# A change to a kernel

A Trainium2 kernel in raw Bass. Each change is traced through the code before it is run; then its result is given, and at the end why.

## The inputs

The reference program's inputs, by name, type and shape:

~~~text
L0_attn_x: float32 [2, 1024, 256]
L0_attn_norm_w: float32 [256]
L0_attn_norm_b: float32 [256]
L0_attn_x_proj_w: float32 [256, 256]
L0_attn_dt_proj_w: float32 [256, 128]
L0_attn_dt_proj_b: float32 [256]
L0_attn_A_log: float32 [256, 64]
L0_attn_D_param: float32 [256]
L0_attn_out_proj_w: float32 [256, 256]
L0_ffn_gate_w: float32 [64, 256]
L0_ffn_gate_bias: float32 [64]
L0_ffn_w_up_shared: float32 [256, 512]
L0_ffn_w_down_shared: float32 [512, 256]
L0_ffn_w1_experts: float32 [64, 256, 128]
L0_ffn_w2_experts: float32 [64, 128, 256]
~~~

## The kernel

This version passes the check below. Parts that the changes do not touch are left out, as marked.

~~~python
import numpy as np
import concourse.bass as bass
from concourse import mybir
from contextlib import ExitStack
P = 128
T = 2048
NBATCH = 2
L = T // NBATCH
D = 256
N = 64
RANK = 128
PERIOD = 64
EXPERTS, TOPK, GROUPS, TOPG = 64, 6, 8, 4
INTER, SHARED = 128, 512
SCALE = 2.5
EPS = 1e-5
BIG = 1e30
TT = T // P
BLK = 8
CH = D // BLK
PAIRS = CH // 2
SL = NBATCH * PAIRS
GRP = 8
NFILL = 4
MOE_SLOTS = [s for s in range(SL) if s % 4 != 3]
MPI = len(MOE_SLOTS)
NMT = MPI * (BLK - 1)
NXT = NMT + 1
assert NMT >= (T * TOPK + EXPERTS * (P - 1)) // P
PARTS = 3
PLOAD = 16 * (2 * PARTS + 1)
RING = 12
def state_space_and_experts(nc, x, xprojT, dtT, vecs, A_l, outT, gateT, gbias, w_up, w_down, w1, w2, out):
    f32, bf16 = mybir.dt.float32, mybir.dt.bfloat16
    i32, u32 = mybir.dt.int32, mybir.dt.uint32
    ALU, ACT, AX = mybir.AluOpType, mybir.ActivationFunctionType, mybir.AxisListType
    ctx = ExitStack()
    with ctx:
        def sb(name, shape, dt=f32):
            return ctx.enter_context(nc.sbuf_tensor(name, shape, dt))
        def sem(name):
            return ctx.enter_context(nc.semaphore(name))
        parts_d = nc.dram_tensor("parts_d", (2, PARTS, D + CH, T), bf16, kind="Internal").ap()
        xg_d = nc.dram_tensor("xg_d", (NXT * P, D), f32, kind="Internal").ap()
        yg_d = nc.dram_tensor("yg_d", (NMT * P, D), f32, kind="Internal").ap()
        ys_d = nc.dram_tensor("ys_d", (D, NBATCH, L), f32, kind="Internal").ap()
        map_d = nc.dram_tensor("map_d", (2 * P, 1), u32, kind="Internal").ap()
        X = sb("X", [P, TT, D])
        XN = sb("XN", [P, TT, D])
# ... lines 50 to 56 left out
        Acur = sb("Acur", [P, NBATCH, PAIRS])
        B2 = sb("B2", [P, T])
        CB = sb("CB", [P, NBATCH, PERIOD, 32])
        H = sb("H", [P, 2 * GRP, L])
        U = sb("U", [P, 4, L])
        GS = sb("GS", [P, 2, L])
        PD = sb("PD", [PARTS * CH, NBATCH, L], bf16)
        PG = sb("PG", [PARTS * CH, NBATCH, L], bf16)
        sel = sb("sel", [PARTS * CH, PAIRS, P], bf16)
        YS = sb("YS", [P, 2, 512])
        XG = sb("XG", [P, 2, D])
        W1 = sb("W1", [P, 2, 2, INTER])
        W2 = sb("W2", [P, 2, D])
        XT = sb("XT", [P, 2, P])
        RL = sb("RL", [P, P])
        AS = sb("AS", [P, P])
        YO = sb("YO", [P, 2, D])
        ps = ctx.enter_context(nc.psum_tensor("ps", [P, 8, 512], f32))
# ... lines 75 to 95 left out
        OH = H[:, 4:10, :]
# ... lines 97 to 115 left out
        wend_in = sem("wend_in")
# ... lines 117 to 149 left out
        dt_bcast = sem("dt_bcast")
        g_bcast = sem("g_bcast")
        a_ready = sem("a_ready")
        g_dve = sem("g_dve")
        g_act = sem("g_act")
        gs_ready = sem("gs_ready")
        u_pool = sem("u_pool")
        scan_done = sem("scan_done")
# ... lines 158 to 160 left out
        moe_xT = sem("moe_xT")
        moe_L1 = sem("moe_L1")
# ... lines 163 to 176 left out
        s_parts = [sem(f"parts_loaded{b}") for b in range(2)]
        s_ys = [sem(f"y_stored{b}") for b in range(2)]
        s_mx = [sem(f"moe_loaded{b}") for b in range(2)]
        s_mo = [sem(f"moe_stored{b}") for b in range(2)]
        s_yT = sem("yT_loaded")
        s_g = [sem(f"rows_gathered{b}") for b in range(RING)]
        s_os = [sem(f"out_stored{b}") for b in range(2)]
        def row(n):
            return H[:, 8 + (n % RING) // 4, (n % 4) * D:(n % 4 + 1) * D]
        def at_least_0(value):
            return max(value, 0) if isinstance(value, int) else value
        block = ctx.enter_context(nc.Block())
        JOBS = ([("xnT", q, "act") for q in range(8)] + [("xn2T", q, "dve") for q in range(8)]
                + [("logit", q, "act") for q in range(2)] + [("B", q, "dve") for q in range(4)]
                + [("dpre", q, "act") for q in range(4)] + [("dt", q, "dve") for q in range(8)]
                + [("C", q, "dve") for q in range(2)]
                + [("prefix", q, "dve") for q in range(4)])
        JN = {(k, q): n for n, (k, q, _) in enumerate(JOBS)}
        STORED = [0, 6, 12, 24]
        def evac_no(n):
            return sum(1 for _, _, c in JOBS[:n + 1] if c == JOBS[n][2])
        @block.sync
        def _(sp):
# ... lines 200 to 224 left out
            sp.wait_ge(parts_stored, 16 * (24 + 12))
            def load_parts(block_no, b):
                sp.dma_start(Acur[:, b, :], Aneg[:, bass.ds(block_no * PAIRS, PAIRS)]).then_inc(s_parts[b], 16)
                for kind, dst in ((0, PD), (1, PG)):
                    for a in range(PARTS):
                        sp.dma_start(dst[a * CH:(a + 1) * CH, b, :],
                                     parts_d[kind, a, bass.ds(block_no * CH, CH), b * L:(b + 1) * L])\
                            .then_inc(s_parts[b], 16)
            sp.wait_ge(aneg_ready, 2)
            load_parts(0, 0)
# ... lines 235 to 241 left out
            sp.wait_ge(map_loaded, 16)
            def load_expert(m, par):
                e = sp.value_load(emap[0:1, bass.ds(m, 1)], min_val=0, max_val=EXPERTS - 1)
                sp.dma_start(XG[:, par, :], xg_d[bass.ds(m * P, P), :]).then_inc(s_mx[par], 16)
                sp.dma_start(W1[:, par, :, :],
                             w1[bass.ds(e, 1)].rearrange("e (k p) i -> p (e k) i", p=P)).then_inc(s_mx[par], 16)
                sp.dma_start(W2[:, par, :],
                             w2[bass.ds(e, 1)].rearrange("e p n -> (e p) n")).then_inc(s_mx[par], 16)
            def store_fill(F, blk, s, f):
                G = F // NFILL if isinstance(F, int) else None
                par = f % 2
                sp.wait_ge(y_evac, F + 1)
                b, half = (s // PAIRS), (s // GRP) % 2
                for d2 in range(2):
                    dst = ys_d.rearrange("(k w g q) b (f j x) -> k w b f q j g x", k=BLK, w=2, q=2, f=NFILL, j=4)
                    dst = dst[bass.ds(blk, 1), half, b, f, d2].rearrange("k j g x -> (k j) g x")
                    src = YS[d2:96 + d2 + 1:32, par, :].rearrange("j (g x) -> j g x", g=GRP)
                    sp.dma_start(dst, src).then_inc(s_ys[par], 16)
            def body(it, moe):
                sp.wait_ge(g_bcast, it * SL)
                sp.wait_ge(a_ready, it * SL)
                load_parts(it, 1)
                for s in range(SL):
                    if s == PAIRS:
                        sp.wait_ge(g_bcast, it * SL + PAIRS)
                        sp.wait_ge(a_ready, it * SL + PAIRS)
                        load_parts(it + 1, 0)
                    if s in MOE_SLOTS and moe:
                        j = MOE_SLOTS.index(s)
                        m = (it - 1) * MPI + j
                        sp.wait_ge(moe_L2, m)
                        load_expert(m + 1, (j + 1) % 2)
                    if s % 2 == 1:
                        f = (s % GRP) // 2
                        F = (it * 4 + s // GRP - 1) * NFILL + f
                        if not (isinstance(F, int) and F < 0):
                            ps_, pblk = ((s - GRP), it) if s >= GRP else (s - GRP + SL, it - 1)
                            store_fill(F, pblk, ps_, f)
                    if s in MOE_SLOTS and moe:
                        sp.wait_ge(moe_out, m + 1)
                        sp.dma_start(yg_d[bass.ds(m * P, P), :], YO[:, j % 2, :]).then_inc(s_mo[j % 2], 16)
            body(0, False)
            sp.wait_ge(scattered, 16 * TT * TOPK)
            load_expert(0, 0)
            with sp.Fori(1, BLK) as it:
                body(it, True)
            for f in range(NFILL):
                store_fill((BLK * 4 - 1) * NFILL + f, BLK - 1, SL - GRP, f)
            sp.wait_ge(scan_done, BLK * SL)
            sp.dma_start(wup, w_up.rearrange("(k p) m -> p k m", p=P)).then_inc(wend_in, 16)
            sp.dma_start(wdn, w_down.rearrange("(k p) m -> p k m", p=P)).then_inc(wend_in, 16)
            sp.dma_start(wo, outT).then_inc(wend_in, 16)
            for par in range(2):
                sp.wait_ge(s_ys[par], 2 * 16 * (BLK * 4 * NFILL // 2))
            for h in range(2):
                sp.dma_start(H[:, 4 + 2 * h:6 + 2 * h, :],
# ... lines 298 to 301 left out
            for par in range(2):
                sp.wait_ge(s_os[par], 16 * TT // 2)
                sp.wait_ge(s_mo[par], 16 * NMT // 2)
                sp.wait_ge(s_mx[par], at_least_0(48 * (NMT // 2 + (1 - par))))
            sp.wait_ge(s_parts[0], PLOAD * (BLK + 1))
        @block.gpsimd
        def _(pool):
            nc.gpsimd.memset(CB[:, :, :, :], 0.0).then_inc(zero_set, 1)
            nc.gpsimd.memset(ident[:, :], 0.0).then_inc(pchain, 1)
            nc.gpsimd.memset(sel[:, :, :], 0.0).then_inc(pchain, 1)
            pool.wait_ge(pchain, 1)
            nc.gpsimd.affine_select(out=ident[:, :], in_=ident[:, :], compare_op=ALU.not_equal, fill=1.0,
                                    base=0, pattern=[[-1, P]], channel_multiplier=1).then_inc(consts, 1)
            pool.wait_ge(pchain, 2)
            for a in range(PARTS):
                pool.wait_ge(consts, a + 1)
                v = sel[a * CH:(a + 1) * CH, :, :].rearrange("p j (h n) -> p j h n", h=2)
                nc.gpsimd.affine_select(out=v, in_=v, compare_op=ALU.not_equal, fill=1.0, base=0,
                                        pattern=[[-2, PAIRS], [-1, 2], [0, N]], channel_multiplier=1)\
                    .then_inc(consts, 1)
            pool.wait_ge(consts, 4)
            pool.wait_ge(parts_stored, 16 * (24 + 12))
            pool.wait_ge(dt_ready_p, 8)
            nc.gpsimd.memset(tri, 1.0).then_inc(pchain, 1)
            nc.gpsimd.memset(ltri, 1.0).then_inc(pchain, 1)
            nc.gpsimd.memset(onesb, 1.0).then_inc(consts, 1)
            nc.gpsimd.memset(U[:, 0, 0:1], 0.0).then_inc(u_pool, 2)
            nc.gpsimd.iota(iota_e, pattern=[[1, EXPERTS]], base=0, channel_multiplier=0,
                           allow_small_or_imprecise_dtypes=True).then_inc(consts, 1)
            nc.gpsimd.iota(small[:, 800:802], pattern=[[P, 2]], base=0, channel_multiplier=1,
                           allow_small_or_imprecise_dtypes=True).then_inc(consts, 1)
            pool.wait_ge(pchain, 4)
            tv = tri.rearrange("p (g h) -> p g h", g=GROUPS)
            nc.gpsimd.affine_select(out=tv, in_=tv, compare_op=ALU.is_gt, fill=0.0, base=0,
                                    pattern=[[1, GROUPS], [-1, GROUPS]], channel_multiplier=0)\
                .then_inc(consts, 1)
            nc.gpsimd.affine_select(out=ltri, in_=ltri, compare_op=ALU.is_gt, fill=0.0, base=0,
                                    pattern=[[1, P]], channel_multiplier=-1).then_inc(consts, 1)
            def scatter(k, t):
                pool.indirect_dma_start(xg_d, bass.IndirectOffsetOnAxis(ap=slot[:, k, t:t + 1].bitcast(u32), axis=0),
                                        XN[:, t, :], None).then_inc(scattered, 16)
            def body(it, moe):
                for s in range(SL):
                    i = it * SL + s
                    if not moe:
                        for q in range(3):
                            scatter((3 * s + q) // TT, (3 * s + q) % TT)
                    elif s % 2 == 0:
                        v = (it - 1) * (SL // 2) + s // 2
                        pool.wait_ge(gs_ready, v + 1)
                        pool.wait_ge(scan_done, at_least_0(i - 3))
                        nc.gpsimd.tensor_tensor(U[:, s % 4, :], GS[:, (s // 2) % 2, :],
                                                B2[:, (s // PAIRS) * L:(s // PAIRS + 1) * L], ALU.mult)\
                            .then_inc(u_pool, 1)
            pool.wait_ge(slots_ready, 1)
            pool.wait_ge(zeros_stored, 16 * ((NXT + 7) // 8))
            body(0, False)
            with pool.Fori(1, BLK) as it:
                body(it, True)
            for par in range(2):
                pool.wait_ge(s_mo[par], 16 * NMT // 2)
            pool.wait_ge(y_filled, BLK * 4 * NFILL)
            for t in range(TT):
                for k in range(TOPK):
                    n = t * TOPK + k
                    pool.wait_ge(comb, at_least_0(n - RING + 1))
                    pool.indirect_dma_start(row(n), None, yg_d,
                                            bass.IndirectOffsetOnAxis(ap=slot[:, k, t:t + 1].bitcast(u32), axis=0))\
                        .then_inc(s_g[n % RING], 16)
        @block.scalar
        def _(act):
            for ln in range(2):
                act.wait_ge(stats_ready, ln + 1)
                nc.scalar.activation(rstd[:, :], rtmp[:, 0, :], ACT.Sqrt).then_inc(sqrt_ready, 1)
            for q in range(8):
                act.wait_ge(job_done, JN["xnT", q] + 1)
                h, g4 = q % 2, q // 2
                nc.scalar.copy(xnT[:, h, 512 * g4:512 * g4 + 512], ps[:, JN["xnT", q] % 8, :])\
                    .then_inc(act_evac, 1)
            for q in range(2):
                n = JN["logit", q]
                act.wait_ge(job_done, n + 1)
                nc.scalar.activation(U[:, 2, q * 512:(q + 1) * 512], ps[:, n % 8, :], ACT.Exp, scale=-1.0)\
                    .then_inc(act_evac, 1)
            act.wait_ge(w_in, 80)
            nc.scalar.activation(Aneg[:, 0:P], Aneg[:, 0:P], ACT.Exp).then_inc(a_exp, 1)
            for q in range(4):
                n = JN["dpre", q]
                act.wait_ge(job_done, n + 1)
                nc.scalar.copy(dpre[:, 512 * q:512 * q + 512], ps[:, n % 8, :]).then_inc(act_evac, 1)
            for q in range(4):
                act.wait_ge(z_ready, q + 1)
                nc.scalar.activation(e_t, e_t, ACT.Exp).then_inc(e_ready, 1)
                act.wait_ge(e_ready, 2 * q + 1)
                nc.scalar.activation(l_t, e_t, ACT.Ln, bias=1.0).then_inc(e_ready, 1)
                for kind in range(2):
                    act.wait_ge(dt_ready_p, 2 * q + kind + 1)
                    act.wait_ge(parts_stored, 16 * STORED[q])
                    nc.scalar.copy(prt3[:, 2 * kind, :], dtg[:, kind, :]).then_inc(part1_ready, 1)
                for kind in range(2):
                    act.wait_ge(part2_ready, 2 * q + kind + 1)
                    nc.scalar.copy(prt3[:, 2 * kind + 1, :], res[:, kind, :]).then_inc(part1_ready, 1)
            act.wait_ge(parts_stored, 16 * (24 + 12))
            def body(it, moe):
                for s in range(SL):
                    i = it * SL + s
                    b, pair = s // PAIRS, s % PAIRS
                    if pair == 0:
                        act.wait_ge(s_parts[b], (it + 1) * PLOAD)
                    act.wait_ge(dt_bcast, i + 1)
                    dtp = ps[:, 2 * (s % 2):2 * (s % 2) + 2, :]
                    nc.scalar.activation(dtp, dtp, ACT.Exp, scale=Acur[:, b, pair:pair + 1])\
                        .then_inc(a_ready, 1)
                    if moe and s % 2 == 0:
                        v = (it - 1) * (SL // 2) + s // 2
                        act.wait_ge(g_bcast, i + 1)
                        act.wait_ge(u_pool, v + 1)
                        nc.scalar.copy(GS[:, (s // 2) % 2, :].rearrange("p (a c) -> p a c", a=2), ps[:, 4:6, :])\
                            .then_inc(gs_ready, 1)
                    if moe and s in MOE_SLOTS:
                        m = (it - 1) * MPI + MOE_SLOTS.index(s)
                        act.wait_ge(moe_T, m + 1)
                        nc.scalar.copy(XT[:, :, :].rearrange("p k t -> p (k t)"), ps[:, 7, 0:D])\
                            .then_inc(moe_xT, 1)
                        act.wait_ge(moe_relu, m + 1)
                        act.wait_ge(moe_L2, m)
                        nc.scalar.activation(AS[:, :], RL[:, :], ACT.Square).then_inc(moe_sq, 1)
                    if s % 2 == 1:
                        f = (s % GRP) // 2
                        evac_fill((it * 4 + s // GRP - 1) * NFILL + f, f)
            def evac_fill(F, f):
                if isinstance(F, int) and F < 0:
                    return
                act.wait_ge(y_filled, F + 1)
                act.wait_ge(s_ys[f % 2], at_least_0(32 * (F // 2) if isinstance(F, int) else (F - f % 2) * 16))
                nc.scalar.copy(YS[:, f % 2, :], ps[:, 6, :]).then_inc(y_evac, 1)
            body(0, False)
            with act.Fori(1, BLK) as it:
                body(it, True)
            for f in range(NFILL):
                evac_fill((BLK * 4 - 1) * NFILL + f, f)
            for q in range(4):
                for it_ in range(4):
                    n = 4 * q + it_
                    act.wait_ge(up_mm, n + 1)
                    act.wait_ge(up_sq, at_least_0(n - 1))
                    nc.scalar.activation(U[:, n % 2, 0:512], ps[:, n % 2, :], ACT.Relu).then_inc(up_relu, 1)
        @block.vector
        def _(dve):
            count = [0]
            def link(ins):
                count[0] += 1
                ins.then_inc(chain, 1)
                dve.wait_ge(chain, count[0])
            V = nc.vector
            def layernorm(src, dst, ln):
                for k in range(TT):
                    if ln == 0 and k == 0:
# ... lines 460 to 465 left out
                link(ins)
                V.tensor_scalar(rtmp[:, 0, :], mv[:, :, 1], EPS, None, ALU.add).then_inc(stats_ready, 1)
                dve.wait_ge(sqrt_ready, ln + 1)
                link(V.reciprocal(rstd[:, :], rstd[:, :]))
# ... lines 470 to 481 left out
            for q in range(8):
# ... lines 483 to 485 left out
                V.tensor_scalar(xn2T[:, h, 512 * g4:512 * g4 + 512], ps[:, n % 8, :], vec[:, h, 0:1], vec[:, h, 1:2],
                                ALU.mult, ALU.add).then_inc(dve_evac, 1)
            for q in range(4):
                n = JN["B", q]
                dve.wait_ge(job_done, n + 1)
                V.tensor_copy(B2[:, 512 * q:512 * q + 512], ps[:, n % 8, :]).then_inc(dve_evac, 1)
            dve.wait_ge(a_exp, 1)
            V.tensor_scalar(Aneg[:, 0:P], Aneg[:, 0:P], -1.0, None, ALU.mult).then_inc(aneg_ready, 1)
            V.memset(Aneg[:, P:], 0.0).then_inc(aneg_ready, 1)
            for q in range(4):
# ... lines 496 to 501 left out
                dve.wait_ge(dve_evac, evac_no(n))
                V.scalar_tensor_tensor(e_t, z_t, -1.0, z_t, ALU.mult, ALU.min).then_inc(z_ready, 1)
                dve.wait_ge(e_ready, 2 * q + 2)
                link(V.tensor_scalar(u_t, e_t, 1.0, None, ALU.add))
# ... lines 506 to 587 left out
            for q in range(4):
                n = JN["prefix", q]
                dve.wait_ge(job_done, n + 1)
                dst = pos if q < 2 else tot
                V.tensor_copy(dst[:, 512 * (q % 2):512 * (q % 2) + 512], ps[:, n % 8, :]).then_inc(dve_evac, 1)
            dve.wait_ge(dve_evac, evac_no(JN["prefix", 3]))
            run = t64(rb)
# ... lines 595 to 620 left out
                .then_inc(slots_ready, 1)
            dve.wait_ge(map_stored, 32)
            dve.wait_ge(slots_ready, 1)
            def product(i, s, u, on_dve):
                b = s // PAIRS
                dve.wait_ge(g_bcast, i + 1)
                V.tensor_tensor(U[:, s % 4, :].rearrange("p (a c) -> p a c", a=2), ps[:, 4:6, :],
                                B2[:, b * L:(b + 1) * L].rearrange("p (a c) -> p a c", a=2), ALU.mult)\
                    .then_inc(g_dve, 1)
            def body(it, moe):
                for s in range(SL):
                    i = it * SL + s
                    G = it * 4 + s // GRP
                    if not moe:
                        nd = i
                    else:
                        nd = SL + (it - 1) * (SL // 2) + s // 2
                    if not moe:
                        product(i, s, None, True)
                    if s % GRP == 0:
                        dve.wait_ge(y_filled, at_least_0((G - 1) * NFILL))
                    if moe and s % 2 == 0:
                        dve.wait_ge(u_pool, at_least_0((it - 1) * (SL // 2) + s // 2 + 3))
                    else:
                        dve.wait_ge(g_dve, nd + 1)
                    dve.wait_ge(a_ready, i + 1)
                    V.tensor_tensor_scan(H[:, (s // GRP % 2) * GRP + s % GRP, :],
                                         ps[:, 2 * (s % 2):2 * (s % 2) + 2, :].rearrange("p a c -> p (a c)"),
                                         U[:, s % 4, :], 0.0, ALU.mult, ALU.add).then_inc(scan_done, 1)
                    if moe and s in MOE_SLOTS:
                        j = MOE_SLOTS.index(s)
                        m = (it - 1) * MPI + j
                        dve.wait_ge(moe_L1, m + 1)
                        dve.wait_ge(moe_sq, m)
                        V.tensor_scalar(RL[:, :], ps[:, 7, 256:384], 0.0, None, ALU.max).then_inc(moe_relu, 1)
                    if moe and s % 2 == 0:
                        product(i + 1, s + 1, None, True)
                    if moe and s in MOE_SLOTS:
                        dve.wait_ge(moe_L2, m + 1)
                        dve.wait_ge(s_mo[j % 2], at_least_0((m - j % 2) * 8))
                        V.tensor_copy(YO[:, j % 2, :], ps[:, 7, 0:D]).then_inc(moe_out, 1)
            body(0, False)
            with dve.Fori(1, BLK) as it:
                body(it, True)
            dve.wait_ge(s_yT, 32)
            for h in range(2):
                for b in range(2):
                    yv = H[:, 4 + 2 * h + b, :].rearrange("p (r c) -> p r c", r=PERIOD)
                    xv = xnT[:, h, b * L:(b + 1) * L].rearrange("p (c r) -> p r c", r=PERIOD)
                    zv = H[:, 12 + 2 * h + b, :].rearrange("p (c r) -> p r c", r=PERIOD)
                    V.scalar_tensor_tensor(zv, xv, vec[:, h, 3:4], yv, ALU.mult, ALU.add).then_inc(z2_ready, 1)
            for q in range(4):
                for i4 in range(4):
                    n = 4 * q + i4
                    dve.wait_ge(up_relu, n + 1)
                    V.tensor_tensor(H[:, i4 // 2, (i4 % 2) * 512:(i4 % 2) * 512 + 512], U[:, n % 2, 0:512],
                                    U[:, n % 2, 0:512], ALU.mult).then_inc(up_sq, 1)
                for t in range(4 * q, 4 * q + 4):
                    for k in range(TOPK):
# ... lines 680 to 683 left out
                        V.scalar_tensor_tensor(X[:, t, :], row(n), wn[:, t, k:k + 1], X[:, t, :], ALU.mult, ALU.add)\
                            .then_inc(comb, 1)
                    dve.wait_ge(comb, TOPK * (t + 1))
                    dve.wait_ge(fin_mm, t + 1)
                    if t < 2:
                        dve.wait_ge(s_mo[t % 2], 16 * NMT // 2)
                    else:
                        dve.wait_ge(s_os[t % 2], 16 * (t // 2))
# ... lines 692 to 694 left out
        def _(pe):
            mm = nc.tensor.matmul
            for n, (kind, q, _) in enumerate(JOBS):
# ... lines 698 to 702 left out
                if kind in ("xnT", "xn2T"):
                    if q == 0:
                        pe.wait_ge(consts, 1)
                        pe.wait_ge(xn_ready, 1 if kind == "xnT" else 2)
                    src = XN if kind == "xnT" else XN2
                    h, g4 = q % 2, q // 2
# ... lines 709 to 744 left out
            pe.wait_ge(act_evac, evac_no(JN["dpre", 3]))
            def y_quarter(F, s, b, qq, last):
                f = F[1]
                hb = H[:, (s // GRP % 2) * GRP:(s // GRP % 2) * GRP + GRP, :]\
                    .rearrange("p g (c r) -> p g c r", r=PERIOD)
                for j in range(4):
                    r = f * 16 + j * 4 + qq
                    o = ps[32 * j:32 * j + 32, 6, :].rearrange("p (g a c) -> p g a c", g=GRP, a=4)[:, :, qq, :]
                    ins = mm(o, CB[:, b, r, :], hb[:, :, :, r], start=True, stop=True)
                if last:
                    ins.then_inc(y_filled, 1)
            def body(it, moe):
                for s in range(SL):
                    i = it * SL + s
                    b, pair = s // PAIRS, s % PAIRS
                    if pair == 0:
                        pe.wait_ge(s_parts[b], (it + 1) * PLOAD)
                    pe.wait_ge(scan_done, at_least_0(i - 1))
                    for c in range(2):
                        ins = mm(ps[:, 2 * (s % 2) + c, :], sel[:, pair, :], PD[:, b, 512 * c:512 * c + 512],
                                 start=True, stop=True)
                    ins.then_inc(dt_bcast, 1)
                    if not moe:
                        pe.wait_ge(g_dve, i)
                    elif s % 2 == 0:
                        pe.wait_ge(g_dve, at_least_0(SL + (it - 1) * (SL // 2) + s // 2))
                    else:
                        pe.wait_ge(gs_ready, at_least_0((it - 1) * (SL // 2) + s // 2 + 1))
                    for c in range(2):
                        ins = mm(ps[:, 4 + c, :], sel[:, pair, :], PG[:, b, 512 * c:512 * c + 512],
                                 start=True, stop=True)
                    ins.then_inc(g_bcast, 1)
                    isM = moe and s in MOE_SLOTS
                    if isM:
                        j = MOE_SLOTS.index(s)
                        m = (it - 1) * MPI + j
                        par = j % 2
                        pe.wait_ge(s_mx[par], at_least_0(((m - par) // 2 + 1) * 48 if isinstance(m, int) else (m - par) * 24 + 48))
                        pe.wait_ge(moe_out, m)
                        for k in range(2):
                            ins = nc.tensor.transpose(ps[:, 7, k * P:(k + 1) * P], XG[:, par, k * P:(k + 1) * P],
                                                      ident[:, :])
                        ins.then_inc(moe_T, 1)
                    Fg = it * 4 + s // GRP - 1
                    has_y = not (isinstance(Fg, int) and Fg < 0)
                    sp_ = (s - GRP) % SL
                    yb, f, hf = sp_ // PAIRS, (s % GRP) // 2, s % 2
                    if has_y and hf == 0:
                        if f == 0:
                            pe.wait_ge(scan_done, (Fg + 1) * GRP)
                        pe.wait_ge(y_evac, Fg * NFILL + f)
                    if has_y:
                        y_quarter((None, f), sp_, yb, 2 * hf, False)
                    if isM:
                        pe.wait_ge(moe_xT, m + 1)
                        for k in range(2):
                            ins = mm(ps[:, 7, 256:384], W1[:, par, k, :], XT[:, k, :], start=(k == 0), stop=(k == 1))
                        ins.then_inc(moe_L1, 1)
                    if has_y:
                        y_quarter((None, f), sp_, yb, 2 * hf + 1, hf == 1)
                    if isM:
                        pe.wait_ge(moe_sq, m + 1)
                        mm(ps[:, 7, 0:D], AS[:, :], W2[:, par, :], start=True, stop=True).then_inc(moe_L2, 1)
            body(0, False)
            with pe.Fori(1, BLK) as it:
                body(it, True)
            for f in range(NFILL):
                if f == 0:
                    pe.wait_ge(scan_done, BLK * SL)
                pe.wait_ge(y_evac, at_least_0((BLK * 4 - 1) * NFILL + f))
                for qq in range(4):
                    y_quarter((None, f), SL - GRP, 1, qq, qq == 3)
            pe.wait_ge(wend_in, 48)
            for q in range(4):
                for i4 in range(4):
                    n = 4 * q + i4
                    pe.wait_ge(up_relu, at_least_0(n - 1))
                    for k in range(2):
                        ins = mm(ps[:, n % 2, :], wup[:, k, i4 * P:(i4 + 1) * P], xnT[:, k, 512 * q:512 * q + 512],
# ... lines 824 to 827 left out
                for t in range(4 * q, 4 * q + 4):
                    pe.wait_ge(out_ready, at_least_0(t - 1))
                    b = t // 8
                    o = ps[:, 2 + t % 2, 0:D]
# ... lines 832 to 838 left out
def kernel(**inputs):
# ... lines 840 to 843 left out
    wp = np.concatenate([wp[:RANK], wp[RANK:RANK + N], wp[RANK:RANK + N], wp[RANK + N:], wp[RANK + N:]])
    def rows(m):
        return m.reshape(2, P, -1).transpose(1, 0, 2)
    arrays = {
# ... lines 848 to 862 left out
    args = [nc.dram_tensor(k, v.shape, mybir.dt.from_np(v.dtype), kind="ExternalInput").ap() for k, v in arrays.items()]
    args.append(nc.dram_tensor("out_dram", (T, D), mybir.dt.float32, kind="ExternalOutput").ap())
# ... lines 865 to 868 left out
~~~

## The check

Each version is built for the chip and then run in the instruction-level simulator with its race detector on. The run must end, and the outputs must be finite and agree with the reference within bounds. A version can fail by a data race, a semaphore race, a deadlock, NaN or inf, wrong values, a read of memory that it has not written, or a refusal by the build. The simulator fills memory that was never written with NaN and refuses most reads of bytes that still belong to an earlier tile. The race detector takes semaphore waits and drains, with what follows from them, as order. Queue order serves between TensorE's matmuls and transposes, except in the row-tile case below; on another engine it does not order a compute instruction's write after an earlier compute instruction's read, whatever the distance. It also counts as data races, when nothing orders them, two engines on one PSUM bank and 32-partition quadrant, reads included; two matmuls from different row tiles of one tiling mode into one bank and quadrant; and two Pool instructions in which different Q7 cores both read or both write the same 16 partitions, the cores being counted from each operand's start partition. A wait on an engine's compute instruction covers its earlier compute instructions. Most reads of SBUF or PSUM bytes last written under another tensor's name are refused, padding included.

## Change 1, to the kernel above

~~~diff
--- before.py
+++ after.py
@@ -22,10 +22,13 @@
 SL = NBATCH * PAIRS
 GRP = 8
 NFILL = 4
-MOE_SLOTS = [s for s in range(SL) if s % 4 != 3]
+PRE = 2
+NPRE = PRE * SL
+MOE_SLOTS = [s for s in range(SL) if s % 8 != 7]
 MPI = len(MOE_SLOTS)
-NMT = MPI * (BLK - 1)
+NMT = MPI * (BLK - PRE)
 NXT = NMT + 1
+DLEAD, GLEAD = 1, 3
 assert NMT >= (T * TOPK + EXPERTS * (P - 1)) // P
 PARTS = 3
 PLOAD = 16 * (2 * PARTS + 1)
@@ -185,6 +188,14 @@
             return H[:, 8 + (n % RING) // 4, (n % 4) * D:(n % 4 + 1) * D]
         def at_least_0(value):
             return max(value, 0) if isinstance(value, int) else value
+        def early(it, c):
+            return isinstance(it, int) and it * SL + c < NPRE
+        def by_vector(it, c):
+            return it * SL + c if early(it, c) else NPRE + (it - PRE) * (SL // 2) + c // 2
+        def by_gpsimd(it, c):
+            return 0 if early(it, c) else (it - PRE) * (SL // 2) + (c + 1) // 2
+        def on_gpsimd(it, c):
+            return not early(it, c) and c % 2 == 0
         block = ctx.enter_context(nc.Block())
         JOBS = ([("xnT", q, "act") for q in range(8)] + [("xn2T", q, "dve") for q in range(8)]
                 + [("logit", q, "act") for q in range(2)] + [("B", q, "dve") for q in range(4)]
@@ -258,17 +269,15 @@
                     src = YS[d2:96 + d2 + 1:32, par, :].rearrange("j (g x) -> j g x", g=GRP)
                     sp.dma_start(dst, src).then_inc(s_ys[par], 16)
             def body(it, moe):
-                sp.wait_ge(g_bcast, it * SL)
-                sp.wait_ge(a_ready, it * SL)
-                load_parts(it, 1)
                 for s in range(SL):
-                    if s == PAIRS:
-                        sp.wait_ge(g_bcast, it * SL + PAIRS)
-                        sp.wait_ge(a_ready, it * SL + PAIRS)
-                        load_parts(it + 1, 0)
+                    if s % PAIRS == 0:
+                        sp.wait_ge(g_bcast, it * SL + s)
+                        sp.wait_ge(dt_bcast, it * SL + s)
+                        sp.wait_ge(a_ready, it * SL + s)
+                        load_parts(it + s // PAIRS, 1 - s // PAIRS)
                     if s in MOE_SLOTS and moe:
                         j = MOE_SLOTS.index(s)
-                        m = (it - 1) * MPI + j
+                        m = (it - PRE) * MPI + j
                         sp.wait_ge(moe_L2, m)
                         load_expert(m + 1, (j + 1) % 2)
                     if s % 2 == 1:
@@ -280,10 +289,11 @@
                     if s in MOE_SLOTS and moe:
                         sp.wait_ge(moe_out, m + 1)
                         sp.dma_start(yg_d[bass.ds(m * P, P), :], YO[:, j % 2, :]).then_inc(s_mo[j % 2], 16)
-            body(0, False)
+            for it in range(PRE):
+                body(it, False)
             sp.wait_ge(scattered, 16 * TT * TOPK)
             load_expert(0, 0)
-            with sp.Fori(1, BLK) as it:
+            with sp.Fori(PRE, BLK) as it:
                 body(it, True)
             for f in range(NFILL):
                 store_fill((BLK * 4 - 1) * NFILL + f, BLK - 1, SL - GRP, f)
@@ -340,24 +350,24 @@
             def scatter(k, t):
                 pool.indirect_dma_start(xg_d, bass.IndirectOffsetOnAxis(ap=slot[:, k, t:t + 1].bitcast(u32), axis=0),
                                         XN[:, t, :], None).then_inc(scattered, 16)
-            def body(it, moe):
+            def body(it):
                 for s in range(SL):
-                    i = it * SL + s
-                    if not moe:
-                        for q in range(3):
-                            scatter((3 * s + q) // TT, (3 * s + q) % TT)
-                    elif s % 2 == 0:
-                        v = (it - 1) * (SL // 2) + s // 2
-                        pool.wait_ge(gs_ready, v + 1)
-                        pool.wait_ge(scan_done, at_least_0(i - 3))
-                        nc.gpsimd.tensor_tensor(U[:, s % 4, :], GS[:, (s // 2) % 2, :],
-                                                B2[:, (s // PAIRS) * L:(s // PAIRS + 1) * L], ALU.mult)\
-                            .then_inc(u_pool, 1)
+                    c = s + GLEAD - 1
+                    if on_gpsimd(it, c):
+                        pool.wait_ge(gs_ready, by_gpsimd(it, c) + 1)
+                        pool.wait_ge(scan_done, it * SL + c - 3)
+                        b = c // PAIRS % NBATCH
+                        nc.gpsimd.tensor_tensor(U[:, c % 4, :], GS[:, c // 2 % 2, :], B2[:, b * L:(b + 1) * L],
+                                                ALU.mult).then_inc(u_pool, 1)
             pool.wait_ge(slots_ready, 1)
             pool.wait_ge(zeros_stored, 16 * ((NXT + 7) // 8))
-            body(0, False)
-            with pool.Fori(1, BLK) as it:
-                body(it, True)
+            for k in range(TOPK):
+                for t in range(TT):
+                    scatter(k, t)
+            for it in range(PRE):
+                body(it)
+            with pool.Fori(PRE, BLK) as it:
+                body(it)
             for par in range(2):
                 pool.wait_ge(s_mo[par], 16 * NMT // 2)
             pool.wait_ge(y_filled, BLK * 4 * NFILL)
@@ -402,30 +412,30 @@
                     act.wait_ge(part2_ready, 2 * q + kind + 1)
                     nc.scalar.copy(prt3[:, 2 * kind + 1, :], res[:, kind, :]).then_inc(part1_ready, 1)
             act.wait_ge(parts_stored, 16 * (24 + 12))
+            def decay(it, c):
+                b, pair = c // PAIRS % NBATCH, c % PAIRS
+                if pair == 0:
+                    act.wait_ge(s_parts[b], (it + c // SL + 1) * PLOAD)
+                act.wait_ge(dt_bcast, it * SL + c + 1)
+                dtp = ps[:, 2 * (c % 2):2 * (c % 2) + 2, :]
+                nc.scalar.activation(dtp, dtp, ACT.Exp, scale=Acur[:, b, pair:pair + 1]).then_inc(a_ready, 1)
             def body(it, moe):
                 for s in range(SL):
-                    i = it * SL + s
-                    b, pair = s // PAIRS, s % PAIRS
-                    if pair == 0:
-                        act.wait_ge(s_parts[b], (it + 1) * PLOAD)
-                    act.wait_ge(dt_bcast, i + 1)
-                    dtp = ps[:, 2 * (s % 2):2 * (s % 2) + 2, :]
-                    nc.scalar.activation(dtp, dtp, ACT.Exp, scale=Acur[:, b, pair:pair + 1])\
-                        .then_inc(a_ready, 1)
-                    if moe and s % 2 == 0:
-                        v = (it - 1) * (SL // 2) + s // 2
-                        act.wait_ge(g_bcast, i + 1)
-                        act.wait_ge(u_pool, v + 1)
-                        nc.scalar.copy(GS[:, (s // 2) % 2, :].rearrange("p (a c) -> p a c", a=2), ps[:, 4:6, :])\
-                            .then_inc(gs_ready, 1)
                     if moe and s in MOE_SLOTS:
-                        m = (it - 1) * MPI + MOE_SLOTS.index(s)
+                        m = (it - PRE) * MPI + MOE_SLOTS.index(s)
                         act.wait_ge(moe_T, m + 1)
-                        nc.scalar.copy(XT[:, :, :].rearrange("p k t -> p (k t)"), ps[:, 7, 0:D])\
-                            .then_inc(moe_xT, 1)
+                        nc.scalar.copy(XT[:, :, :].rearrange("p k t -> p (k t)"), ps[:, 7, 0:D]).then_inc(moe_xT, 1)
+                    decay(it, s + DLEAD)
+                    if moe and s in MOE_SLOTS:
                         act.wait_ge(moe_relu, m + 1)
                         act.wait_ge(moe_L2, m)
                         nc.scalar.activation(AS[:, :], RL[:, :], ACT.Square).then_inc(moe_sq, 1)
+                    c = s + GLEAD
+                    if on_gpsimd(it, c):
+                        act.wait_ge(g_bcast, it * SL + c + 1)
+                        act.wait_ge(u_pool, by_gpsimd(it, c) + 1)
+                        nc.scalar.copy(GS[:, c // 2 % 2, :].rearrange("p (a c) -> p a c", a=2), ps[:, 4:6, :])\
+                            .then_inc(gs_ready, 1)
                     if s % 2 == 1:
                         f = (s % GRP) // 2
                         evac_fill((it * 4 + s // GRP - 1) * NFILL + f, f)
@@ -435,8 +445,11 @@
                 act.wait_ge(y_filled, F + 1)
                 act.wait_ge(s_ys[f % 2], at_least_0(32 * (F // 2) if isinstance(F, int) else (F - f % 2) * 16))
                 nc.scalar.copy(YS[:, f % 2, :], ps[:, 6, :]).then_inc(y_evac, 1)
-            body(0, False)
-            with act.Fori(1, BLK) as it:
+            for c in range(DLEAD):
+                decay(0, c)
+            for it in range(PRE):
+                body(it, False)
+            with act.Fori(PRE, BLK) as it:
                 body(it, True)
             for f in range(NFILL):
                 evac_fill((BLK * 4 - 1) * NFILL + f, f)
@@ -621,46 +634,41 @@
                 .then_inc(slots_ready, 1)
             dve.wait_ge(map_stored, 32)
             dve.wait_ge(slots_ready, 1)
-            def product(i, s, u, on_dve):
-                b = s // PAIRS
-                dve.wait_ge(g_bcast, i + 1)
-                V.tensor_tensor(U[:, s % 4, :].rearrange("p (a c) -> p a c", a=2), ps[:, 4:6, :],
+            def product(it, c):
+                b = c // PAIRS % NBATCH
+                dve.wait_ge(g_bcast, it * SL + c + 1)
+                V.tensor_tensor(U[:, c % 4, :].rearrange("p (a c) -> p a c", a=2), ps[:, 4:6, :],
                                 B2[:, b * L:(b + 1) * L].rearrange("p (a c) -> p a c", a=2), ALU.mult)\
                     .then_inc(g_dve, 1)
             def body(it, moe):
                 for s in range(SL):
-                    i = it * SL + s
                     G = it * 4 + s // GRP
-                    if not moe:
-                        nd = i
-                    else:
-                        nd = SL + (it - 1) * (SL // 2) + s // 2
-                    if not moe:
-                        product(i, s, None, True)
                     if s % GRP == 0:
                         dve.wait_ge(y_filled, at_least_0((G - 1) * NFILL))
-                    if moe and s % 2 == 0:
-                        dve.wait_ge(u_pool, at_least_0((it - 1) * (SL // 2) + s // 2 + 3))
+                    if on_gpsimd(it, s):
+                        dve.wait_ge(u_pool, by_gpsimd(it, s) + 3)
                     else:
-                        dve.wait_ge(g_dve, nd + 1)
-                    dve.wait_ge(a_ready, i + 1)
+                        dve.wait_ge(g_dve, by_vector(it, s) + 1)
+                    dve.wait_ge(a_ready, it * SL + s + 1)
                     V.tensor_tensor_scan(H[:, (s // GRP % 2) * GRP + s % GRP, :],
                                          ps[:, 2 * (s % 2):2 * (s % 2) + 2, :].rearrange("p a c -> p (a c)"),
                                          U[:, s % 4, :], 0.0, ALU.mult, ALU.add).then_inc(scan_done, 1)
                     if moe and s in MOE_SLOTS:
                         j = MOE_SLOTS.index(s)
-                        m = (it - 1) * MPI + j
+                        m = (it - PRE) * MPI + j
                         dve.wait_ge(moe_L1, m + 1)
                         dve.wait_ge(moe_sq, m)
                         V.tensor_scalar(RL[:, :], ps[:, 7, 256:384], 0.0, None, ALU.max).then_inc(moe_relu, 1)
-                    if moe and s % 2 == 0:
-                        product(i + 1, s + 1, None, True)
-                    if moe and s in MOE_SLOTS:
                         dve.wait_ge(moe_L2, m + 1)
-                        dve.wait_ge(s_mo[j % 2], at_least_0((m - j % 2) * 8))
+                        dve.wait_ge(s_mo[j % 2], (m - j % 2) * 8)
                         V.tensor_copy(YO[:, j % 2, :], ps[:, 7, 0:D]).then_inc(moe_out, 1)
-            body(0, False)
-            with dve.Fori(1, BLK) as it:
+                    if not on_gpsimd(it, s + GLEAD):
+                        product(it, s + GLEAD)
+            for c in range(GLEAD):
+                product(0, c)
+            for it in range(PRE):
+                body(it, False)
+            with dve.Fori(PRE, BLK) as it:
                 body(it, True)
             dve.wait_ge(s_yT, 32)
             for h in range(2):
@@ -753,38 +761,44 @@
                     ins = mm(o, CB[:, b, r, :], hb[:, :, :, r], start=True, stop=True)
                 if last:
                     ins.then_inc(y_filled, 1)
+            def bcast_dt(it, c):
+                b, pair = c // PAIRS % NBATCH, c % PAIRS
+                pe.wait_ge(scan_done, at_least_0(it * SL + c - 1))
+                for k in range(2):
+                    ins = mm(ps[:, 2 * (c % 2) + k, :], sel[:, pair, :], PD[:, b, 512 * k:512 * k + 512],
+                             start=True, stop=True)
+                ins.then_inc(dt_bcast, 1)
+            def bcast_g(it, c):
+                b, pair = c // PAIRS % NBATCH, c % PAIRS
+                if pair == 0:
+                    pe.wait_ge(s_parts[b], (it + c // SL + 1) * PLOAD)
+                if on_gpsimd(it, c - 1):
+                    pe.wait_ge(gs_ready, by_gpsimd(it, c))
+                else:
+                    pe.wait_ge(g_dve, by_vector(it, c))
+                for k in range(2):
+                    ins = mm(ps[:, 4 + k, :], sel[:, pair, :], PG[:, b, 512 * k:512 * k + 512],
+                             start=True, stop=True)
+                ins.then_inc(g_bcast, 1)
             def body(it, moe):
                 for s in range(SL):
-                    i = it * SL + s
-                    b, pair = s // PAIRS, s % PAIRS
-                    if pair == 0:
-                        pe.wait_ge(s_parts[b], (it + 1) * PLOAD)
-                    pe.wait_ge(scan_done, at_least_0(i - 1))
-                    for c in range(2):
-                        ins = mm(ps[:, 2 * (s % 2) + c, :], sel[:, pair, :], PD[:, b, 512 * c:512 * c + 512],
-                                 start=True, stop=True)
-                    ins.then_inc(dt_bcast, 1)
-                    if not moe:
-                        pe.wait_ge(g_dve, i)
-                    elif s % 2 == 0:
-                        pe.wait_ge(g_dve, at_least_0(SL + (it - 1) * (SL // 2) + s // 2))
-                    else:
-                        pe.wait_ge(gs_ready, at_least_0((it - 1) * (SL // 2) + s // 2 + 1))
-                    for c in range(2):
-                        ins = mm(ps[:, 4 + c, :], sel[:, pair, :], PG[:, b, 512 * c:512 * c + 512],
-                                 start=True, stop=True)
-                    ins.then_inc(g_bcast, 1)
                     isM = moe and s in MOE_SLOTS
                     if isM:
                         j = MOE_SLOTS.index(s)
-                        m = (it - 1) * MPI + j
+                        m = (it - PRE) * MPI + j
                         par = j % 2
-                        pe.wait_ge(s_mx[par], at_least_0(((m - par) // 2 + 1) * 48 if isinstance(m, int) else (m - par) * 24 + 48))
+                        pe.wait_ge(s_mx[par], (m - par) * 24 + 48)
                         pe.wait_ge(moe_out, m)
                         for k in range(2):
                             ins = nc.tensor.transpose(ps[:, 7, k * P:(k + 1) * P], XG[:, par, k * P:(k + 1) * P],
                                                       ident[:, :])
                         ins.then_inc(moe_T, 1)
+                    bcast_dt(it, s + DLEAD)
+                    if isM:
+                        pe.wait_ge(moe_xT, m + 1)
+                        for k in range(2):
+                            ins = mm(ps[:, 7, 256:384], W1[:, par, k, :], XT[:, k, :], start=(k == 0), stop=(k == 1))
+                        ins.then_inc(moe_L1, 1)
                     Fg = it * 4 + s // GRP - 1
                     has_y = not (isinstance(Fg, int) and Fg < 0)
                     sp_ = (s - GRP) % SL
@@ -795,18 +809,18 @@
                         pe.wait_ge(y_evac, Fg * NFILL + f)
                     if has_y:
                         y_quarter((None, f), sp_, yb, 2 * hf, False)
-                    if isM:
-                        pe.wait_ge(moe_xT, m + 1)
-                        for k in range(2):
-                            ins = mm(ps[:, 7, 256:384], W1[:, par, k, :], XT[:, k, :], start=(k == 0), stop=(k == 1))
-                        ins.then_inc(moe_L1, 1)
-                    if has_y:
                         y_quarter((None, f), sp_, yb, 2 * hf + 1, hf == 1)
                     if isM:
                         pe.wait_ge(moe_sq, m + 1)
                         mm(ps[:, 7, 0:D], AS[:, :], W2[:, par, :], start=True, stop=True).then_inc(moe_L2, 1)
-            body(0, False)
-            with pe.Fori(1, BLK) as it:
+                    bcast_g(it, s + GLEAD)
+            for c in range(GLEAD):
+                bcast_g(0, c)
+            for c in range(DLEAD):
+                bcast_dt(0, c)
+            for it in range(PRE):
+                body(it, False)
+            with pe.Fori(PRE, BLK) as it:
                 body(it, True)
             for f in range(NFILL):
                 if f == 0:
~~~

### Trace

1. Hunks in diff order:
   - Constants: PRE=2, NPRE=64, 28 MOE slots, NMT=28*6=168, leads DLEAD=1 and GLEAD=3.
   - Helpers: `early`, `by_vector`, `by_gpsimd`, `on_gpsimd`.
   - Sync: part loads at s=0 and s=16 with a new `dt_bcast` wait, expert index from PRE, two unrolled bodies.
   - Pool: 96 scatters first, then products for c=s+2 into U[:, c%4], reading GS and B2.
   - Scalar: `decay` at s+1 (banks 0-3), XT copy first, GS copy at c=s+3 (banks 4-5).
   - Vector: three products in a prelude, product s+3 last in the slot.
   - Tensor: `bcast_dt` at s+1, `bcast_g` at s+3 last, L1 moved before y.

2. Sizes. The old NMT was 24*7=168, the same value. The assert bound is (12288+8128)//128=159, which holds. Loads number 169: 85 on parity 0 and 84 on parity 1. The final waits 48*(84+(1-par)) match. MPI=28 is even, so m%2 equals j%2 in every trip.

3. Helper counts at the border. For c=64, written (1,32), `on_gpsimd` is true and `by_gpsimd` is -16+16=0. `bcast_g(1,32)` looks at c-1=63, early, and waits g_dve >= 64-16+16=64, products 0..63. `bcast_g(1,33)` waits gs_ready >= -16+17=1. Middle trip it=4, c=10: v=32+5=37, and by_vector=64+32+5=101, which is 64 early products plus odd ones 65..137, 37 of them, so 101. The counts agree.

4. Part buffers. At it, s=0, sync waits for all three counters to reach 32*it, then refills buffer 1. Its old readers are broadcasts and decays 16..31 of the previous trip, all counted. `bcast_g(it,16)` at slot 13 waits on s_parts[1] >= (it+1)*PLOAD. `bcast_dt` lacks that wait; `bcast_dt(16)` at slot 15 follows the waiting `bcast_g(16)` on the same queue. For c=32 the wait is (it+2)*PLOAD, filled at s=16. Block 8 reads rows 256..287 of parts_d, which has D+CH=288, and Aneg beyond P, zeroed.

5. U slots written by Vector. Does product c=s+3 overwrite what scan s-1 may still read? Vector queue order gives nothing here under the check. Product c waits g_bcast >= c+1. That matmul follows `bcast_dt(it,s+1)`, which waited scan_done >= s, meaning scans 0..s-1. Scan s-1=c-4 is therefore finished, with nothing to spare. In the prelude, product 2 writes U slot 2, and `bcast_g(2)` waits g_dve >= 2, covering earlier Vector work.

6. U slots written by Pool. Product c waits scan_done >= c-3, so scan c-4 is done. Scan c waits u_pool >= v+3; u_pool starts at 2 from the memset, so product v is included. GS is double buffered: copy v waits u_pool >= v+1, meaning product v-2 done. All three relations hold in a middle trip.

7. PSUM banks. `bcast_dt(c)` waits for scan c-2 before overwriting banks 2*(c%2). `bcast_g(c)` waits for the consumer of c-1 before banks 4-5. Bank 7 passes through moe_out, moe_T, moe_xT, moe_L1, moe_relu, moe_sq, moe_L2 in a chain, so no two engines meet there. The Trainium skill's PSUM page asks for a guard per bank and quadrant, and this chain supplies one.

8. Does the new order deadlock? At slot s, Tensor transposes after moe_out >= m (Vector slot s-1), and issues `bcast_dt(s+1)` after scan s-1. Scalar copies XT having finished slot s-1, whose GS copy s+2 needs `bcast_g(s+2)` from Tensor slot s-1. Vector scan s needs decay s from Scalar slot s-1. L2 needs Square, which needs the relu after scan s and L1. No edge points forward, so the chain moves.

9. The last trip, it=7, with the leads running past slot 255.
   - Decay 256 writes banks 0-1 at s=31. The tail matmuls write `ps[:, n % 2, :]`. Tensor waits y_evac >= 124, and fill 123 is evacuated by Scalar at s=31 after that decay. Ordered.
   - Vector product 257 writes U[:,1] at s=30, before scan 255, so scan_done >= 256 covers it.
   - Pool at s=30 has c=32: `on_gpsimd(7,32)` is true, and it writes `U[:, c % 4, :]`, which is U[:,0,:], after gs_ready >= 97 and scan_done >= 253. It raises u_pool to 2+97=99.

10. Who waits for that last increment? Scan 254 waits u_pool >= 80+15+3=98. Scalar's last GS copy, (7,34), waits 80+17+1=98. No printed wait asks for 99, since scan 256 never runs. Pool's later waits are on s_mo, y_filled and comb, and its next signals are the s_g of the gathers.

11. Who touches U[:,0] next? Scalar's tail: `nc.scalar.activation(U[:, n % 2, 0:512], ps[:, n % 2, :], ACT.Relu)`, n=0, waits up_mm >= 1 and up_sq >= 0. Could another route order it behind Pool? up_mm 1 comes from Tensor, which waited wend_in >= 48, scan_done >= 256 and y_evac >= 124..127. The wend_in loads are issued by sync after scan_done >= 256. Vector's waits up to scan 255 reach u_pool 98 only; Scalar's likewise. Lines 824-827 of Tensor start inside the first up matmul call, so they hold no wait ahead of it. The s_g increments reach only the later combine. Pool product 256 and the relu write both write U[:,0,0:512] with nothing ordering them, and Vector's square reads the same bytes.

12. In time the product probably ends before the relu, so values would likely be right, but for this pair the detector counts only order from semaphore waits or drains. The old code had no product past slot 255, so this access is new. The same product's reads of GS and B2 could also meet tail reuse; where wup, wdn and wo lie is left out, so that remains open.

13. Weighing. Steady-state counts, banks, buffers and progress close. The one surviving fault is the surplus Pool product for c=256, written to U slot 0 and never waited for before Scalar reuses that slot in the closing MLP. It holds on every schedule as a missing order. The forecast is a data race reported at U, with Pool's multiply against Scalar's Relu.

Verdict before the run: it fails with a data race (chance of passing: 7 in 100).

### Result

The version failed with a data race.

~~~text
RaceCondition: Single-core race (core 0)
WRITE(GS) without proper synchronization with prior op READ(GS) which is Pool instruction #213, but this WRITE is only synchronized with Pool instructions through #212. The current op is SDMA packets on HWDGE queue of SP (qSPDynamicHW) engines 0,1,2,3,4,5,6,7,8,9,10,11,12,13,14,15 (#1123 on engine 0).
Prior Instruction I-1996 :  PL TensorTensor wait:S[scan_done]>=R[Pool_tmp_1993] out=[dt.float32@U_set:[[4096, 128], [1, 1024]]] in=[dt.float32@GS_set:[[2048, 128], [1, 1024]], dt.float32@B2_set:[[2048, 128], [1, 1024]]] op=AluOpType.mult  update:S[u_pool]++1
Current Instruction I-1503 :  SP DMACopy out=[dt.float32@GS_set:[[2048, 128], [1, 512]]] in=[dt.float32@outT_dram_set:[[512, 128], [1, 512]]] queue=qSPDynamicHW mode=Copy oob_is_err=True cce_op=AluOpType.bypass single_packet=False ant_dge_precooked=True  update:S[wend_in]+=16
~~~

## Trying a fix

Steps 9 to 12 found it: Pool #213 is surplus product 256, which reads GS slot 0. Synchronization through #212 covers only product 254; outT's load (#1123) overwrites GS. Sync needs u_pool 99 before all three weight loads, whose wend_in also orders Scalar's U write.

~~~diff
--- before.py
+++ after.py
@@ -299,4 +299,5 @@
                 store_fill((BLK * 4 - 1) * NFILL + f, BLK - 1, SL - GRP, f)
             sp.wait_ge(scan_done, BLK * SL)
+            sp.wait_ge(u_pool, by_gpsimd(BLK, 0) + 3)
             sp.dma_start(wup, w_up.rearrange("(k p) m -> p k m", p=P)).then_inc(wend_in, 16)
             sp.dma_start(wdn, w_down.rearrange("(k p) m -> p k m", p=P)).then_inc(wend_in, 16)
~~~

The count is 96 + 3 = 99: two from the memset and 97 products, so the wait is reachable and covers the last one. Tensor's wend_in wait carries that order to Scalar's Relu. Scalar's last GS copy is already covered by sync's y_evac wait for 128, and product 257 by scan 255. Pool needs nothing from these loads to issue product 256, so no cycle arises. Left-out tail lines could hide a second fault, a modest risk. Chance of passing: 88 in 100.

The patched version passed the check.

The run confirms that sync's `u_pool` wait clears the failure and hides no further one in this check; the patched version was not run on a chip. It cures the fault and keeps both leads and the 28 slots, but the weight loads can no longer overlap product 256. "#212 covers only product 254" is loose at best: it covers Pool's earlier instructions as well. "before all three weight loads" asks for more than the printed lines prove: a wait before `wo` would serve GS and still carry order through `wend_in` 48. Where `wup` and `wdn` lie is left out.

## Why change 1 failed

The check supplies the rule: on another engine than Tensor, queue order does not put a compute instruction's write after an earlier compute instruction's read, and between engines, or between an engine and a DMA, only semaphore waits and drains give order. The original kernel made no product beyond slot 255, and scan 254 waited for the last Pool product (114=2+112), so `scan_done` was enough.

Nothing orders the pair on a chip either. The overwritten GS read alone spoils only a product no scan uses; a late Pool write to `U[:, 0, :]` after the Relu would spoil the MLP. That timing is not run.

The trace in hindsight. The forecast of a data race was right, and steps 9 and 10 decided it. The reported victim differs. Step 13 is false in "The one surviving fault" and "a data race reported at U": there were at least two unordered reuses of the product's operands, and the report names GS. Step 12 had left that pair open because the placement of `wo` is not printed; the message settles it. The U pair of step 11 was not reported, but it follows from the printed waits, and the patched version closes it through sync's wait and `wend_in`.

To carry over. When a software pipeline gains a lead that runs past the last slot, list the surplus instructions, and for every buffer each one reads or writes find what orders it before the closing phase reuses that buffer: a wait that covers it or a later compute instruction of its engine, a drain, or queue order where that serves. A wait on the last consumer does not by itself cover a product that has no consumer; it covered product 257 only because Vector issued that product before scan 255, while product 256 was on Pool.
